# A change to a kernel

A Trainium2 kernel in raw Bass. Each change is traced through the code before it is run; then its result is given, and at the end why.

## The inputs

From the reference program:

~~~python
kernel_name = 'mk_prb_d2_jaxref_r8_1f216a'
~~~

The reference program's inputs, by name, type and shape:

~~~text
L0_attn_x: float32 [8, 512, 128]
L0_attn_Wq: float32 [128, 128]
L0_attn_Wk: float32 [128, 128]
L0_attn_Wv: float32 [128, 128]
L0_attn_Wproj: float32 [128, 128]
L0_attn_lambda_q1: float32 [4]
L0_attn_lambda_k1: float32 [4]
L0_attn_lambda_q2: float32 [4]
L0_attn_lambda_k2: float32 [4]
L0_ffn_weight: float32 [128, 128]
L0_ffn_bias: float32 [128]
L1_attn_Wq: float32 [128, 128]
L1_attn_Wk: float32 [128, 128]
L1_attn_Wv: float32 [128, 128]
L1_attn_Wo: float32 [128, 128]
L1_attn_bo: float32 [128]
L1_ffn_Wqkv: float32 [6, 128, 3072]
L1_ffn_q_scale: float32 [6, 64]
L1_ffn_k_scale: float32 [6, 64]
L1_ffn_Wo: float32 [6, 1024, 128]
L1_ffn_ln_g: float32 [6, 128]
L1_ffn_ln_b: float32 [6, 128]
L1_ffn_W1: float32 [6, 128, 682]
L1_ffn_b1: float32 [6, 682]
L1_ffn_W2: float32 [6, 341, 128]
L1_ffn_b2: float32 [6, 128]
~~~

## The kernel

This version passes the check below. Parts that the changes do not touch are left out, as marked.

~~~python
from contextlib import ExitStack
import itertools
import numpy as np
import concourse.bass as bass
from concourse import mybir
F32 = mybir.dt.float32
BF16 = mybir.dt.bfloat16
ALU = mybir.AluOpType
ACT = mybir.ActivationFunctionType
AX = mybir.AxisListType
P = 128
D = 128
B = 8
T = 512
# ... lines 15 to 17 left out
H = 16
# ... lines 19 to 21 left out
PAD = 32
GH = P // PAD
NG = H // GH
KS = 9 * HD
MROW = 96
RING = 4
# ... lines 28 to 30 left out
DH = 64
INNER = H * DH
WIN = 32
NW = P // WIN
DI = int(D * 4 * 2 / 3)
DCH = 3
DLAST = DI - 2 * P
LAMBDA_INIT = 0.8 - 0.6 * float(np.exp(-0.3 * 1))
# ... lines 39 to 45 stand in the diff
C_ALL = C_XP + 4 * NT * DH
def constants():
    c = np.zeros((P, C_ALL), np.float32)
    i = np.arange(P)
    c[:, C_ID:C_ID + P] = np.eye(P)
# ... lines 51 to 53 left out
    w, r = np.arange(P)[:, None] % WIN, np.arange(2 * WIN)[None, :] - WIN
# ... lines 55 to 72 left out
def program(nc, x, consts, wqkv0, wproj0, wff0, rows0, wqkv1, wo1, wqkv, wo, qkscale, w1, w2, cols, b2, out):
    with ExitStack() as outer:
        def sb(name, shape, dt=F32, ctx=outer):
            return ctx.enter_context(nc.sbuf_tensor(name, shape, dt))
        PS = outer.enter_context(nc.psum_tensor("PS", [P, 8, 512], F32))
        CT = sb("CT", [P, C_ALL])
# ... lines 79 to 84 stand in the diff
        XL = sb("XL", [P, B, SLOTS, D])
        scratch = nc.dram_tensor("scratch", (2, 2, 3, P, T), BF16, kind="Internal").ap()
# ... lines 87 to 90 left out
        def rsqrt(link, y, v, t):
            link(nc.vector.tensor_scalar(y.bitcast(I32), v.bitcast(I32), -0.5, float(0x5F3759DF), ALU.mult, ALU.add))
            for _ in range(3):
# ... lines 94 to 101 left out
        def phase(ctx):
            mine = used[:]
            used.clear()
            def clear():
                with nc.Block() as block:
                    @block.gpsimd
                    def _(pool):
# ... lines 109 to 112 left out
        def normalise_rows(block, src, sem, sums, sqs):
# ... lines 114 to 116 left out
            def _(dve):
# ... lines 118 to 142 left out
            def _(act):
# ... lines 144 to 153 left out
        with ExitStack() as ctx:
# ... lines 155 to 161 left out
            QT = sb("QT", [P, RING0, GH, T], BF16, ctx)
# ... lines 163 to 173 left out
            Y = sb("Y", [P, NT, D], F32, ctx)
            yt = sb("yt", [P, NT, GH, HV0], F32, ctx)
            rec = sb("rec", [P, NT, GH], F32, ctx)
            YT = sb("YT", [P, T], F32, ctx)
# ... lines 178 to 210 left out
            with ExitStack() as c2:
                def sem(name):
                    return scoped(c2, "a0_" + name)
# ... lines 214 to 218 left out
                s_og, s_yn, s_yt, s_ye = sem("sums_transposed"), sem("group_normal"), sem("y_transposed"), sem("yT_sbuf")
                s_xd, s_dt, s_de = sem("xd"), sem("xd_transposed"), sem("xdT_sbuf")
                s_wo, s_wb, s_ch, s_pc, s_vz = sem("projected"), sem("biased"), sem("dve_chain"), sem("pool_chain"), sem("v_pads")
# ... lines 222 to 224 left out
                s_msk, s_lam, s_exp, s_wqt, s_wft, s_wfe = (sem("masks_cast"), sem("lambda_product"), sem("lambda_exp"), sem("weights_quantised"),
                                                            sem("wT_psum"), sem("wT_sbuf"))
                block = phase(c2)
                GROUPS = B * NG
                PACK = 16 * 18
                scale = float(HD) ** -0.5
                rows = lambda g: slice(PAD * g, PAD * g + PAD)
# ... lines 232 to 240 stand in the diff
                def in_prep(b):
                    return 0 <= b + 2 < B
                def done(b):
                    return 1 <= b <= B
                @block.sync
                def _(sp):
                    xv = x.rearrange("b (t p) d -> p b t d", p=P)
                    for b in range(B):
                        sp.dma_start(X1[:, b * NT:b * NT + NT, :], xv[:, b]).then_inc(s_ld[b], 16)
                        if b == 0:
                            sp.dma_start(CT[:, :], consts).then_inc(s_ct, 16)
# ... lines 252 to 284 left out
                def _(pe):
                    held = [(s_vz, 2)]
                    def claim(sem_, count):
                        pe.wait_ge(*held[0])
                        held[0] = (sem_, count)
                    pe.wait_ge(s_ct, 16)
                    for b, j, k in steps:
# ... lines 292 to 338 left out
                        if done(b) and (j, k) == (1, 3):
                            pe.wait_ge(s_yn, NG * b)
                            claim(s_ye, b)
                            for i in range(NT):
                                ins = pe.transpose(PS[:, 7, cols_(i)], Y[:, i, :], ident)
                            ins.then_inc(s_yt, 1)
                        if done(b) and (j, k) == (2, 0):
                            pe.wait_ge(s_xd, b)
                            claim(s_de, b)
# ... lines 348 to 354 stand in the diff
                                pe.wait_ge(s_wfe, 1)
                                pe.wait_ge(s_cst, 5 * 16)
                            claim(s_wb, b)
                            for i in range(NT):
                                pe.matmul(PS[:, 7, cols_(i)], xdT[:, cols_(i)], WFT[:, :], start=True, stop=False)
                                ins = pe.matmul(PS[:, 7, cols_(i)], YT[:, cols_(i)], WP0[:, :], start=False, stop=True)
                            ins.then_inc(s_wo, 1)
                        if (b, j, k) == (0, 2, 2):
                            pe.wait_ge(s_wqt, 1)
                            claim(s_wfe, 1)
                            pe.transpose(PS[:, 7, 0:P], WF0[:, :], ident).then_inc(s_wft, 1)
# ... lines 366 to 373 left out
                def _(act):
# ... lines 375 to 423 left out
                def _(dve):
# ... lines 425 to 466 left out
                    def centred(i):
                        s = X1[:, i * NT:i * NT + NT, :]
                        dve.wait_ge(s_ld[i], 16)
                        link(dve.tensor_reduce(sums[:, 0, i, :], s, AX.X, ALU.add))
                        yield
                        link(dve.tensor_scalar(sums[:, 0, i, :], sums[:, 0, i, :], -1.0 / D, None, ALU.mult))
                        dve.tensor_tensor(XL[:, i, 1:SLOTS, :], s, wide(sums[:, 0, i, :]), ALU.add).then_inc(s_cen, 1)
                        yield
                    def summed(i):
                        dve.wait_ge(s_sqr, i + 1)
                        dve.tensor_reduce(sums[:, 1, i, :], sqs[:, i % 2, :, :], AX.X, ALU.add).then_inc(s_ss, 1)
                        yield
                    def scaled(lo, hi):
                        bs = slice(lo, hi)
                        dve.wait_ge(s_ss, hi)
                        link(dve.tensor_scalar(flat(bs, 1), flat(bs, 1), 1.0 / D, 1e-5, ALU.mult, ALU.add))
                        rsqrt(link, flat(bs, 2), flat(bs, 1), flat(bs, 3))
                        yield
                        dve.wait_ge(s_cen, hi)
                        for i in range(lo, hi):
                            o = XL[:, i, 1:SLOTS, :]
                            ins = dve.tensor_tensor(o, o, wide(sums[:, 2, i, :]), ALU.mult)
                            if i < 2 or i == hi - 1:
                                ins.then_inc(s_ln, 1)
                            yield
                    def constants_made():
                        dve.wait_ge(s_ct, 16)
                        dve.tensor_copy(identb[:, :], ident).then_inc(s_msk, 1)
                        dve.tensor_copy(winb[:, :, :].rearrange("p a r -> p (a r)"), CT[:, C_WIN:C_ROT]).then_inc(s_msk, 1)
                        dve.tensor_copy(trib[:, :], CT[:, C_TRI:C_TRI + P]).then_inc(s_msk, 1)
                        yield
                        dve.wait_ge(s_cst, 5 * 16)
                        dve.tensor_tensor(qa[:, 0:8], lamv[:, 0:8], lamv[:, 8:16], ALU.mult).then_inc(s_lam, 1)
                        dve.wait_ge(s_lam, 1)
                        dve.tensor_reduce(lam[:, 0:2], qa[:, 0:8].rearrange("p (a c) -> p a c", a=2), AX.X, ALU.add).then_inc(s_lam, 1)
                        dve.wait_ge(s_lam, 2)
                        yield
                    def weights_made():
                        for i, op in enumerate(quant_steps(WF0[:, :], WF0[:, :], 4)):
# ... lines 506 to 510 left out
                            yield
                        dve.wait_ge(s_exp, 1)
                        link(dve.tensor_tensor(lam[:, 4:5], lam[:, 3:4], lam[:, 2:3], ALU.subtract))
                        link(dve.tensor_scalar(lam[:, 5:6], lam[:, 4:5], -LAMBDA_INIT, None, ALU.add))
# ... lines 515 to 521 stand in the diff
                        if j == 0 and k == 0 and b == 0:
                            for _ in early:
# ... lines 524 to 526 left out
                        if k == 1 and 0 <= t - 2 < GROUPS:
                            outputs(t - 2)
                        if in_prep(b) and (j, k) in QKV:
                            i = QKV[j, k]
                            dve.wait_ge(s_qk, NT * n + i + 1)
                            if n >= 4:
                                dve.wait_ge(s_pv, NT * NG * (n - 3))
                            if n >= 2 and i == 0:
                                dve.wait_ge(s_ft, 2 * (n - 1))
                            dve.tensor_copy(V1[:, n % 4, i, :, 0:HV0], PS[:, 7, 2 * D:3 * D].rearrange("p (h e) -> p h e", e=HV0)).then_inc(s_qe, 1)
# ... lines 537 to 543 stand in the diff
                            dve.wait_ge(s_wb, b)
                            dve.tensor_tensor(X1[:, (b - 1) * NT:b * NT, :], X1[:, (b - 1) * NT:b * NT, :], pr[:, :, :], ALU.add)
# ... lines 546 to 548 left out
                        if (b, j, k) in FT:
                            m, a = FT[b, j, k]
                            dve.wait_ge(s_ft, 2 * m + a + 1)
                            if m:
# ... lines 553 to 559 stand in the diff
                            if j == 3 and k == 3:
                                for _ in work:
                                    pass
                @block.gpsimd
                def _(pool):
# ... lines 565 to 601 left out
        with ExitStack() as ctx:
            PT = sb("PT1", [P, 2, GH, NT, T], F32, ctx)
            QT = sb("QT1", [P, RING, GH, T], BF16, ctx)
# ... lines 605 to 614 left out
            Y = sb("Y1", [P, NT, D], F32, ctx)
            YT = sb("YT1", [P, T], F32, ctx)
# ... lines 617 to 619 left out
            with ExitStack() as c2:
                def sem(name):
                    return scoped(c2, name)
# ... lines 623 to 626 left out
                def _(pool):
                    pool.memset(MXS[:, :, :, :, :], 0.0).then_inc(s_v0, 1)
                    pool.wait_ge(s_v0, 1)
                    pool.memset(QT[MROW - PAD:MROW, :, :, :], 0.0).then_inc(s_v0, 1)
                    pool.wait_ge(s_v0, 2)
                    pool.memset(KT[MROW - PAD:MROW, :, :, :], 0.0).then_inc(s_v0, 1)
                    pool.wait_ge(s_v0, 3)
                    pool.memset(KT[MROW:P, :, :, :], 1.0)
                normalise_rows(block, X1, names, sums, sqs)
            with ExitStack() as c2:
# ... lines 637 to 642 stand in the diff
                s_pm, s_pe, s_rq, s_rk = sem("prep_matmul"), sem("prep_sbuf"), sem("q_parts"), sem("k_parts")
                s_wq, s_wk, s_pk = sem("q_written"), sem("k_written"), [sem(f"group_packed{i}") for i in range(RING)]
                s_yt, s_ye, s_wo, s_wb, s_bt = sem("y_transposed"), sem("yT_sbuf"), sem("projected"), sem("biased"), sem("batch_done")
                s_ch, s_pc = sem("dve_chain"), sem("pool_chain")
                block = phase(c2)
                GROUPS = B * NG
                TILES = NT * GH
# ... lines 650 to 653 left out
                rows = lambda g: slice(PAD * g, PAD * g + PAD)
# ... lines 655 to 665 left out
                def _(sp):
# ... lines 667 to 673 left out
                    def packed(s):
                        b, j = s // NG, s % NG
                        if s >= RING:
                            sp.wait_ge(s_sc, TILES * (s - RING + 1))
                        for op, to, done in ((0, QT, s_wq), (1, KT, s_wk)):
                            if j == 0:
                                sp.wait_ge(done, 48 * (b + 1))
                            for r in range(3):
                                for c in range(3):
                                    at = HD * (3 * r + c)
                                    src = scratch[b % 2, op, c if op == 0 else (r + c) % 3, j * GH * HD:(j + 1) * GH * HD]
                                    sp.dma_start(to[at:at + HD, s % RING, :, :],
                                                 src.rearrange("(h e) t -> e h t", e=HD)).then_inc(s_pk[s % RING], 16)
# ... lines 687 to 689 left out
                    for t in range(GROUPS):
                        if t % NG == 2 and t // NG + 1 < B:
                            written(t // NG + 1)
                        if t + 2 < GROUPS:
# ... lines 694 to 707 stand in the diff
                        elif item == V_:
                            for t in range(NT):
                                ins = pe.matmul(PS[:, 7, cols_(t)], xT[:, cols_(t)], W1q[:, 2 * D:3 * D], start=True, stop=True)
                        else:
                            if item == Q_:
                                pe.wait_ge(s_pe, NG * b + XT_ + 1)
# ... lines 714 to 718 left out
                    for t in range(SLOTS1):
                        b, j = t // NG, t % NG
                        for k in range(TILES):
                            if t < GROUPS and k % 2 == 0:
                                n = (TILES * t + k) // 2
                                g, it = k // NT, k % NT
                                if k == 0:
                                    pe.wait_ge(s_pk[t % RING], PACK * (t // RING + 1))
                                if n >= 2:
                                    pe.wait_ge(s_mx, n - 1)
                                for i in range(2):
                                    ins = pe.matmul(PS[:, 2 * (n % 2) + i, :], QT[0:KS, t % RING, g, cols_(it + i)], KT[0:KS, t % RING, g, :],
                                                    start=True, stop=True)
                                ins.then_inc(s_mp, 1)
# ... lines 733 to 746 stand in the diff
                                ins.then_inc(s_mt, 1)
                            if k in (1, 5, 9, 13) and 0 <= t - 2 < GROUPS:
                                s, kt = t - 2, k // 4
                                if kt == 0:
                                    if s % NG == 0:
                                        pe.wait_ge(s_pe, NG * (s // NG) + V_ + 1)
# ... lines 753 to 755 left out
                                pe.wait_ge(s_ex, TILES * s + GH * (kt + 1))
                                for g in range(GH):
                                    ins = pe.matmul(PS[rows(g), 6, :], V2[:, (s // NG) % 2, kt, GH * (s % NG) + g, :], PT[:, s % 2, g, kt, :],
                                                    start=(kt == 0), stop=(kt == NT - 1), skip_group_check=True)
# ... lines 760 to 766 stand in the diff
                            if prepared(t, k):
# ... lines 768 to 780 stand in the diff
                @block.scalar
                def _(act):
                    def prep(b, item):
                        n = NG * b + item + 1
                        act.wait_ge(s_pm, n)
                        if item == XT_:
                            ins = act.activation(xT[:, :], PS[:, 7, :], ACT.Copy)
# ... lines 788 to 795 left out
                        else:
                            if b >= 2:
                                act.wait_ge(s_pv, NT * NG * (b - 1))
                            ins = act.activation(V2[:, b % 2, :, :, 0:HD], PS[:, 7, :].rearrange("p (t h e) -> p t h e", t=NT, e=HD), ACT.Copy)
                        ins.then_inc(s_pe, 1)
                    for item in (XT_, Q_, K_, V_):
                        prep(0, item)
                    for t in range(SLOTS1):
                        b, j = t // NG, t % NG
                        for k in range(TILES):
                            m, s, kt, g = later(t, k)
                            if 0 <= m < GROUPS * TILES:
                                act.wait_ge(s_sc, m + 1)
                                if m % GH == 0 and s >= 2:
                                    act.wait_ge(s_pv, NT * (s - 2) + kt + 1)
                                act.activation(PT[:, s % 2, g, kt, :], PS[:, 4 + m % 2, :], ACT.Exp, scale=scale).then_inc(s_ex, 1)
                            if k == 0 and 0 <= t - 3 < GROUPS:
                                act.wait_ge(s_pv, NT * (t - 2))
# ... lines 814 to 821 stand in the diff
                                prep(*prepared(t, k))
                            if k == 15 and j == 2 and b >= 1:
                                act.wait_ge(s_yt, b)
                                if b >= 2:
                                    act.wait_ge(s_wo, b - 1)
                                act.activation(YT[:, :], PS[:, 7, :], ACT.Copy).then_inc(s_ye, 1)
                @block.vector
                def _(dve):
# ... lines 830 to 834 left out
                    def biased(b):
# ... lines 836 to 838 left out
                        dve.tensor_tensor(pr[:, :, :], PS[:, 7, :].rearrange("p (t d) -> p t d", d=D),
                                          bias1.unsqueeze(1).to_broadcast([P, NT, D]), ALU.add).then_inc(s_wb, 1)
                    for t in range(SLOTS1):
                        b, j = t // NG, t % NG
                        for k in range(0, TILES, 2):
                            if t < GROUPS:
                                m = (TILES * t + k) // 2
                                if k == 0 and t >= 2:
                                    dve.wait_ge(s_ms, t - 1)
# ... lines 848 to 853 stand in the diff
                                s = t - 3
                                dve.wait_ge(s_og, s + 1)
                                if s % NG == 0 and s:
                                    dve.wait_ge(s_yt, s // NG)
                                o = PS[:, 7, :].rearrange("p (t h e) -> p t h e", t=NT, h=GH)
                                link(dve.tensor_scalar(rec[:, :, :], o[:, :, :, HD], 1e-8, None, ALU.add))
                                link(dve.reciprocal(rec[:, :, :], rec[:, :, :]))
                                h0 = GH * (s % NG)
                                yo = Y[:, :, h0 * HD:(h0 + GH) * HD].rearrange("p t (h e) -> p t h e", e=HD)
                                rw = rec[:, :, :].unsqueeze(3).to_broadcast([P, NT, GH, HD])
                                dve.tensor_tensor(yo, o[:, :, :, 0:HD], rw, ALU.mult).then_inc(s_yn, 1)
                                dve.wait_ge(s_yn, s + 1)
                        if t < GROUPS:
                            dve.wait_ge(s_mx, TILES * (t + 1) // 2)
                            if t >= 2:
                                dve.wait_ge(s_mt, t - 1)
# ... lines 870 to 876 left out
                def _(pool):
# ... lines 878 to 906 left out
        with ExitStack() as ctx:
            WQ = sb("WQ", [P, 3 * INNER], F32, ctx)
# ... lines 909 to 920 left out
            Q = two("ls_q", [P, 2 * INNER])
            A = two("ls_a", [P, 2 * INNER])
            R = two("ls_r", [P, 2 * INNER])
            qT = sb("ls_qT", [P, H // 2, P], F32, ctx)
            kT = sb("ls_kT", [P, H // 2, WIN + T], F32, ctx)
            VT = two("ls_vt", [P, 2, H // 2, DH + 1])
# ... lines 927 to 934 left out
            SW, SQ = Q[0], R[0]
            XQ = [R[0][:, (2 + s) * T:(3 + s) * T].rearrange("p (t d) -> p t d", t=NT) for s in range(2)]
            PR, PRT = Q[1][:, 0:INNER], Q[1][:, INNER:]
            Y, YT = R[1][:, 0:INNER], R[1][:, INNER:]
            def sem(name):
                return scoped(ctx, name)
# ... lines 941 to 945 left out
            s_xl = sems("stream_new")
            s_xc, s_xt, s_xe = sem("rows_staged"), sem("rows_transposed"), sem("rowsT_sbuf")
            s_k, s_q, s_v = sem("k_psum"), sem("q_psum"), sem("v_psum")
            s_sqk, s_sqq, s_ve = sem("k_squares"), sem("q_squares"), sem("v_sbuf")
            s_vb = sems("v_windows")
            s_vo, s_po = sem("windows_open"), sem("values_open")
            s_ak, s_aq, s_bk, s_bq = sem("k_cos"), sem("q_cos"), sem("k_sin"), sem("q_sin")
            s_rdk, s_rdq, s_rs, s_nw = sem("k_norms"), sem("q_norms"), sem("rsqrt_first"), sem("rsqrt_steps")
# ... lines 954 to 957 left out
            s_yt, s_yte, s_w, s_res = sem("out_T"), sem("outT_sbuf"), sem("attn_out"), sem("attn_residual")
# ... lines 959 to 964 left out
            TILES = B * NT
            block = phase(ctx)
            def tiles(eng, begin, slot, stage, prep, lead=lambda front, back, order: None, head=None):
                def turn(g, j):
                    front = (g, j + 2) if j < 2 else (g + 1, j - 2)
                    mid = (g, j + 1) if j < 3 else (g + 1, 0)
                    return front + (g * NT + j + 2,), mid + (g * NT + j + 1,), (g, j, g * NT + j)
                def last(j):
                    front, mid, back = turn(B - 1, j)
# ... lines 974 to 993 left out
            def ahead(eng, layer):
                with loop(eng, 0, PAIRS - 1) as p:
                    layer(p, True)
                layer(PAIRS - 1, False)
# ... lines 998 to 1000 left out
            def banks(i, n=1):
                return PS[:, i:i + n, :].rearrange("p b n -> p (b n)")
# ... lines 1003 to 1008 stand in the diff
                with loop(sp, 0, DEPTH) as l:
                    sp.wait_ge(free_attn, l + 1)
                    sp.dma_start(WQ[:, :], wqkv[l]).then_inc(w_attn, 16)
# ... lines 1012 to 1043 left out
            def _(pool):
# ... lines 1045 to 1060 left out
                with loop(pool, 0, DEPTH) as l:
# ... lines 1062 to 1101 left out
                    with loop(pool, 0, PAIRS) as p:
                        m = l * PAIRS + p + 1
                        pool.wait_ge(w_ffn, l * 64 + 64)
                        for s in range(2):
                            pool.wait_ge(s_res, (l + 1) * TILES + 1)
                            pool.wait_ge(s_xl[s], m + PAIRS - 1)
                            pool.tensor_tensor(R[s][:, T:2 * T].rearrange("p (t d) -> p t d", t=NT), XL[:, p + s * PAIRS, 1:SLOTS, :],
                                               B2[:, :].unsqueeze(1).to_broadcast([P, NT, D]), ALU.add).then_inc(f_rb[s], 1)
            @block.tensor
            def _(pe):
                def shift(s, at, b, done):
# ... lines 1113 to 1115 left out
                    pe.matmul(o, CT[:, C_ED:C_ED + P], src[:, b, 0:NT, D // 2:D], start=False, stop=True).then_inc(done, 1)
# ... lines 1117 to 1121 left out
                pe.wait_ge(s_xl[0], PAIRS)
                pe.wait_ge(s_xl[1], PAIRS)
                rows_up(XL[:, 0, 1:SLOTS, :])
                with loop(pe, 0, DEPTH) as l:
                    def prep(b):
                        pe.wait_ge(s_xc, 16 * (l * (B - 1) + b))
# ... lines 1128 to 1134 stand in the diff
                            nf = l * TILES + nf + 1
                            rows = xsT[0][:, XO - 1 + ft * P:XO - 1 + ft * P + P]
                        if back:
                            b, t, n = back
                            n = l * TILES + n + 1
                        if back:
# ... lines 1141 to 1147 stand in the diff
                                    r = slice(a * DH, a * DH + DH)
                                    for w in range(NW):
                                        k0 = t * P + WIN * w
                                        ins = pe.matmul(banks(S_BANK[a])[WIN * w:WIN * w + WIN, i * 2 * WIN:(i + 1) * 2 * WIN],
                                                        qT[r, i, WIN * w:WIN * w + WIN], kT[r, i, k0:k0 + 2 * WIN],
# ... lines 1153 to 1155 left out
                        if front:
# ... lines 1157 to 1159 left out
                            if order == 3:
                                pe.wait_ge(s_res, nf - 2)
                            if order == 2 or ft == 2:
                                pe.wait_ge(s_ak, nf - 1)
                                pe.wait_ge(s_bk, nf - 1)
# ... lines 1165 to 1177 stand in the diff
                            fb, ft, nf = front
                            nf = l * TILES + nf + 1
                            rows = xsT[0][:, XO - 1 + ft * P:XO - 1 + ft * P + P]
# ... lines 1181 to 1186 left out
                        if order == 4:
                            pe.wait_ge(s_aq, (l + 1) * TILES)
                            pe.wait_ge(s_bq, (l + 1) * TILES)
                            for a in range(2):
                                pe.wait_ge(s_res, l * TILES + (a * PAIRS + 1) * NT + 1)
# ... lines 1192 to 1204 left out
                        if back:
                            if front:
                                pe.wait_ge(s_ak, nf)
                                pe.wait_ge(s_bk, nf)
# ... lines 1209 to 1211 left out
                            for i in range(H // 2):
                                for e in range(2):
                                    r = slice(e * DH, e * DH + DH)
                                    o, at = (banks(O_BANK[e]), i * (DH + 1)) if i < H // 2 - 1 else (banks(O_LAST[e]), 0)
                                    for w in range(NW):
                                        ins = pe.matmul(o[WIN * w:WIN * w + WIN, at:at + DH + 1], PRT[r, i * P + WIN * w:i * P + WIN * w + WIN],
# ... lines 1218 to 1232 stand in the diff
                            for i in range(H // 2):
                                c = i * P
# ... lines 1235 to 1242 stand in the diff
                    def ready(p):
                        for s in range(2):
                            pe.wait_ge(s_res, (l + 1) * TILES + 1)
                            pe.wait_ge(s_xl[s], l * PAIRS + p + PAIRS - 1)
                            shift(s, 0, p + s * PAIRS, f_sh[s])
                    def layer(p, more):
                        m = l * PAIRS + p + 1
# ... lines 1250 to 1281 left out
            def _(act):
                with loop(act, 0, DEPTH) as l:
# ... lines 1284 to 1287 left out
                    def slot(front, mid, back, order):
                        if front:
                            fb, ft, nf = front
                            nf, fq = l * TILES + nf + 1, ft % 2
# ... lines 1292 to 1297 left out
                        if front:
                            act.wait_ge(s_k, nf)
                            if order > 1:
                                act.wait_ge(s_rdk, nf - 1)
                            act.activation(SQ[:, INNER:], banks(K_BANK, 2), ACT.Square).then_inc(s_sqk, 1)
                        if order == 4:
                            for a in range(2):
                                act.wait_ge(f_sh[a], l * PAIRS + 1)
                                act.activation(xs[a][:, :, D // 2:D], banks(2 + a)[:, 0:NT * D // 2].rearrange("p (t d) -> p t d", t=NT), ACT.Copy).then_inc(f_xu[a], 1)
# ... lines 1307 to 1311 left out
                        if back:
                            for c in range(2):
                                act.wait_ge(s_pt, 2 * n - 1 + c)
                                act.activation(PRT[:, c * T:c * T + T], banks(PT_BANK[c]), ACT.Copy).then_inc(s_pte, 1)
                        if order == 4:
                            act.wait_ge(s_rdk, (l + 1) * TILES)
# ... lines 1318 to 1342 stand in the diff
                    tiles(act, lambda: prep(0), slot, lambda b: None, prep)
                    def ready(p):
                        m = l * PAIRS + p + 1
                        for s in range(2):
                            act.wait_ge(f_sh[s], m)
                            act.activation(xs[s][:, :, D // 2:D], bank(s, 0)[:, 0:NT * D // 2].rearrange("p (t d) -> p t d", t=NT), ACT.Copy).then_inc(f_xu[s], 1)
                        for s in range(2):
                            act.wait_ge(f_c[s], m)
                            act.activation(XQ[s], xs[s][:, :, :], ACT.Square).then_inc(f_sq[s], 1)
# ... lines 1352 to 1369 left out
            def _(dve):
                with loop(dve, 0, DEPTH) as l:
# ... lines 1372 to 1379 left out
                    def centred(p):
                        m = l * PAIRS + p + 1
                        kf[0] = 0
                        for s in range(2):
                            dve.wait_ge(f_xt[s], m)
                            flink(p, nc.vector.tensor_copy(xs[s][:, :, 0:D // 2], XL[:, p + s * PAIRS, 1:SLOTS, 0:D // 2]))
                        for s in range(2):
                            dve.wait_ge(f_xu[s], m)
                            flink(p, nc.vector.tensor_reduce(fs[:, 0, s, :], xs[s][:, :, :], AX.X, ALU.add))
                            flink(p, nc.vector.tensor_scalar(fs[:, 0, s, :], fs[:, 0, s, :], -1.0 / D, None, ALU.mult))
                            nc.vector.tensor_tensor(xs[s][:, :, :], xs[s][:, :, :], spread(fs[:, 0, s, :]), ALU.add).then_inc(f_c[s], 1)
                    def scaled(p):
                        m = l * PAIRS + p + 1
                        for s in range(2):
                            dve.wait_ge(f_sq[s], m)
                            ins = nc.vector.tensor_reduce(fs[:, 1, s, :], XQ[s], AX.X, ALU.add)
                        flink(p, ins)
                        f = lambda i: fs[:, i].rearrange("p s t -> p (s t)")
                        flink(p, nc.vector.tensor_scalar(f(1), f(1), 1.0 / D, 1e-5, ALU.mult, ALU.add))
                        rsqrt(lambda ins: flink(p, ins), f(2), f(1), f(3))
                        for s in range(2):
                            nc.vector.tensor_tensor(xs[s][:, :, :], xs[s][:, :, :], spread(fs[:, 2, s, :]), ALU.mult).then_inc(f_xn[s], 1)
                        assert kf[0] == NF, kf
                    def slot(front, mid, back, order):
                        if front:
                            fb, ft, nf = front
                            nf, fq = l * TILES + nf + 1, ft % 2
# ... lines 1407 to 1496 left out
        with ExitStack() as c2:
# ... lines 1498 to 1501 left out
            def _(dve):
# ... lines 1503 to 1506 left out
            def _(sp):
# ... lines 1508 to 1543 left out
~~~

## The check

Each version is built for the chip and then run in the instruction-level simulator with its race detector on. The run must end, and the outputs must be finite and agree with the reference within bounds. A version can fail by a data race, a semaphore race, a deadlock, NaN or inf, wrong values, a read of memory that it has not written, or a refusal by the build. The simulator fills memory that was never written with NaN and refuses most reads of bytes that still belong to an earlier tile.

## Change 1, to the kernel above

~~~diff
--- before.py
+++ after.py
@@ -39,7 +39,7 @@
 MAGIC = 1.5 * 2.0 ** 23
 PAIRS = B // 2
 XO = 48
-HEAD = 41
+HEAD = 45
 C_ID, C_SH, C_ED, C_TRI, C_WIN, C_WIN0 = 0, 128, 256, 384, 512, 576
 C_ROT = C_WIN0 + 2 * WIN
 C_XP = C_ROT + 2 * NT * HD
@@ -79,6 +79,7 @@
         ident = CT[:, C_ID:C_ID + P]
         identb = sb("identb", [P, P], BF16)
         winb = sb("winb", [P, 2, 2 * WIN], BF16)
+        selb = sb("selb", [P, P], BF16)
         trib = sb("trib", [P, P], BF16)
         spare = sb("spare", [P, 2])
         X1 = sb("X1", [P, B * NT, D])
@@ -232,9 +233,9 @@
                 cols_ = lambda t: slice(t * P, t * P + P)
                 at_, q0_ = (0, T, 2 * T, T + 3 * P), (0, P, 2 * P, 3 * P)
                 grid = lambda b, js: [(b, j, k) for j in js for k in range(GH)]
-                steps = grid(-2, (0, 1)) + grid(-1, (0, 1)) + grid(-2, (2, 3)) + [x for b in range(B + 1) for x in grid(b, range(NG))]
+                steps = (grid(-2, (0, 1)) + grid(-1, (0,)) + [(-2, 3, 0)] + grid(-1, (1,))[0:3] + [(-2, 3, 2)] + grid(-1, (1,))[3:] + grid(-2, (2,)) + [x for b in range(B + 1) for x in grid(b, range(NG))])
                 FT = {(b, 3, 2 * a): (b + 2, a) for b in range(-2, B - 2) if b != -1 for a in range(2)}
-                EARLY = ((-1, 0), (-1, 1), (-2, 2), (-2, 3))
+                EARLY = {(-2, 0): 1, (-2, 1): 1, (-1, 0): 2, (-1, 1): 2, (-2, 2): 6}
                 SQUARES = [(-2, 1), (-1, 0), (-1, 1)]
                 FT.update({(0, 0, a): (1, a) for a in range(2)})
                 QKV = {(0, 2): 0, (0, 3): 1, (1, 0): 2, (1, 2): 3}
@@ -348,7 +349,7 @@
                             for i in range(NT):
                                 ins = pe.transpose(PS[:, 7, cols_(i)], xd[:, i, :], ident)
                             ins.then_inc(s_dt, 1)
-                        if done(b) and (j, k) == (2, 2):
+                        if done(b) and (j, k) == (2, 3):
                             pe.wait_ge(s_ye, b)
                             pe.wait_ge(s_de, b)
                             if b == 1:
@@ -515,7 +516,7 @@
                         yield
                     early = itertools.chain(centred(2), centred(3), summed(2), centred(4), summed(3), centred(5), summed(4), centred(6), summed(5),
                                             centred(7), summed(6), summed(7), constants_made(), scaled(2, B), weights_made())
-                    for _ in itertools.chain(centred(0), centred(1), summed(0), scaled(0, 1), summed(1), scaled(1, 2)):
+                    for _ in itertools.chain(centred(0), summed(0), scaled(0, 1), centred(1), summed(1), scaled(1, 2)):
                         pass
                     for b, j, k in steps:
                         t, n = NG * b + j, b + 2
@@ -537,7 +538,7 @@
                             dve.tensor_copy(qks[:, n % 2, i, :], PS[:, 7, 0:2 * D]).then_inc(s_qe, 1)
                         if in_prep(b) and (j, k) == (1, 3):
                             normal(n)
-                        if done(b) and (j, k) == (2, 2):
+                        if done(b) and (j, k) == (2, 3):
                             dve.wait_ge(s_wo, b)
                             dve.tensor_tensor(pr[:, :, :], PS[:, 7, :].rearrange("p (t d) -> p t d", d=D),
                                               bias0.unsqueeze(1).to_broadcast([P, NT, D]), ALU.add).then_inc(s_wb, 1)
@@ -553,7 +554,7 @@
                                 dve.wait_ge((s_rq, s_rk)[a], 3 * m)
                             dve.tensor_copy((QR, KR)[a][:, :], PS[:, 7, :]).then_inc(s_fe, 1)
                         if b < 0:
-                            for _ in range(2 if (b, j) in EARLY else 1):
+                            for _ in range(EARLY.get((b, j), 0)):
                                 next(early, None)
                         if 0 <= b < B:
                             next(work, None)
@@ -637,6 +638,7 @@
                 def sem(name):
                     return scoped(c2, "a1_" + name)
                 s_mp, s_mx, s_ms = sem("scores_for_max"), sem("max_taken"), sem("max_parts")
+                s_md = sem("max_rows_dve")
                 s_mt, s_me, s_vz = sem("max_transposed"), sem("max_rows"), sem("v_pads")
                 s_sc, s_ex = sem("scores"), sem("exps")
                 s_pv, s_oe, s_og, s_yn = sem("values_summed"), sem("sums_sbuf"), sem("sums_transposed"), sem("group_normal")
@@ -694,14 +696,14 @@
                             packed(t + 2)
                 @block.tensor
                 def _(pe):
-                    held = [None]
-                    def claim(sem_, count):
-                        if held[0]:
-                            pe.wait_ge(*held[0])
-                        held[0] = (sem_, count)
+                    held = []
+                    def claim(*readers):
+                        for sem_, count in held:
+                            pe.wait_ge(sem_, count)
+                        held[:] = readers
                     def prep(b, item):
                         n = NG * b + item + 1
-                        claim(s_pe, n)
+                        claim((s_pe, n))
                         if item == XT_:
                             for t in range(NT):
                                 ins = pe.transpose(PS[:, 7, cols_(t)], XL[:, b, 1 + t, :], ident)
@@ -733,14 +735,14 @@
                             m, s, kt, g = later(t, k)
                             if 0 <= m < GROUPS * TILES:
                                 if kt == 0:
-                                    pe.wait_ge(s_me, GH * s + g + 1)
+                                    pe.wait_ge((s_me, s_md)[g // 2], GH // 2 * s + g % 2 + 1)
                                 if m >= 2:
                                     pe.wait_ge(s_ex, m - 1)
                                 pe.matmul(PS[:, 4 + m % 2, :], KT[0:MROW + 3, s % RING, g, cols_(kt)], QT[0:MROW + 3, s % RING, g, :],
                                           start=True, stop=True).then_inc(s_sc, 1)
                             if k == 3 and 0 <= t - 1 < GROUPS:
                                 pe.wait_ge(s_ms, t)
-                                claim(s_me, GH * t)
+                                claim((s_me, t * GH // 2), (s_md, t * GH // 2))
                                 for i in range(NT):
                                     ins = pe.matmul(PS[:, 7, cols_(i)], MXS[:, (t - 1) % 2, i, :, :].rearrange("p h k -> p (h k)"),
                                                     identb[:, :], start=True, stop=True)
@@ -760,7 +762,7 @@
                                 ins.then_inc(s_pv, 1)
                             if k == 8 and 0 <= t - 3 < GROUPS:
                                 pe.wait_ge(s_oe, t - 2)
-                                claim(s_yn, t - 2)
+                                claim((s_yn, t - 2))
                                 for i in range(NT):
                                     ins = pe.transpose(PS[:, 7, cols_(i)], OT[:, cols_(i)], ident)
                                 ins.then_inc(s_og, 1)
@@ -768,13 +770,13 @@
                                 prep(*prepared(t, k))
                             if k == 15 and j == 2 and b >= 1:
                                 pe.wait_ge(s_yn, NG * b)
-                                claim(s_ye, b)
+                                claim((s_ye, b))
                                 for i in range(NT):
                                     ins = pe.transpose(PS[:, 7, cols_(i)], Y[:, i, :], ident)
                                 ins.then_inc(s_yt, 1)
                             if k == 11 and j == 3 and b >= 1:
                                 pe.wait_ge(s_ye, b)
-                                claim(s_wb, b)
+                                claim((s_wb, b))
                                 for i in range(NT):
                                     ins = pe.matmul(PS[:, 7, cols_(i)], YT[:, cols_(i)], WO1[:, :], start=True, stop=True)
                                 ins.then_inc(s_wo, 1)
@@ -814,8 +816,8 @@
                                 if t >= 4:
                                     act.wait_ge(s_og, t - 3)
                                 act.activation(OT[:, :], PS[:, 6, :], ACT.Copy).then_inc(s_oe, 1)
-                            if 3 <= k < 3 + GH and 0 <= t - 1 < GROUPS:
-                                h = k - 3
+                            if k in (3, 5) and 0 <= t - 1 < GROUPS:
+                                h = (k - 3) // 2
                                 act.wait_ge(s_mt, t)
                                 act.activation(QT[MROW:MROW + 3, (t - 1) % RING, h, :], PS[PAD * h:PAD * h + 3, 7, :], ACT.Copy).then_inc(s_me, 1)
                             if prepared(t, k):
@@ -848,6 +850,10 @@
                                 dve.wait_ge(s_mp, m + 1)
                                 dve.tensor_reduce(mxs[:, t % 2, k // NT, k % NT:k % NT + 2], PS[:, 2 * (m % 2):2 * (m % 2) + 2, :],
                                                   AX.X, ALU.max, negate=True).then_inc(s_mx, 1)
+                            if k == 4 and 0 <= t - 1 < GROUPS:
+                                dve.wait_ge(s_mt, t)
+                                for h in range(GH // 2, GH):
+                                    dve.tensor_copy(QT[MROW:MROW + 3, (t - 1) % RING, h, :], PS[PAD * h:PAD * h + 3, 7, :]).then_inc(s_md, 1)
                             if k == 12 and j == 3 and b >= 1:
                                 biased(b - 1)
                             if k == 8 and 0 <= t - 3 < GROUPS:
@@ -1003,6 +1009,7 @@
             def windows(l, b, t):
                 return 16 * 2 * (NW + 1) * (l * TILES // 2 + b * NT // 2 + t // 2 + 1)
             K_BANK, Q_BANK, V_BANK, KT_BANK, QT_BANK, Y_BANK = 0, 2, 2, 6, 6, 0
+            V_EARLY = 4
             S_BANK, PT_BANK, O_BANK, O_LAST, W_BANK, X_BANK = (6, 7), (4, 5), (0, 1), (4, 5), 0, 1
             @block.sync
             def _(sp):
@@ -1128,7 +1135,6 @@
                         rows_up(xs[0])
                     def begin():
                         pe.wait_ge(s_xl[0], (l + 1) * PAIRS)
-                        pe.wait_ge(s_xl[1], (l + 1) * PAIRS)
                     def lead(front, back, order):
                         if front:
                             fb, ft, nf = front
@@ -1141,7 +1147,8 @@
                             pe.wait_ge(s_qte, n)
                             pe.wait_ge(s_kte, n)
                             for a in range(2):
-                                pe.matmul(banks(S_BANK[a]), identb[:, :], winb[:, 0 if t else 1, :].unsqueeze(1).to_broadcast([P, H // 2, 2 * WIN]),
+                                r = slice(a * DH, a * DH + DH)
+                                pe.matmul(banks(S_BANK[a]), selb[r, :], winb[r, 0 if t else 1, :].unsqueeze(1).to_broadcast([DH, H // 2, 2 * WIN]),
                                           start=True, stop=False)
                             for i in range(H // 2):
                                 for a in range(2):
@@ -1165,13 +1172,15 @@
                             for c in range(2):
                                 ins = pe.matmul(banks(K_BANK + c), rows, WQ[:, INNER + c * 512:INNER + c * 512 + 512], start=True, stop=True)
                             ins.then_inc(s_k, 1)
-                        if front:
-                            if order > 1:
+                        if front and order > 1:
+                            if order == 2:
+                                pe.wait_ge(s_ve, nf - 1)
+                            else:
                                 pe.wait_ge(s_aq, nf - 1)
                                 pe.wait_ge(s_bq, nf - 1)
                             wv = WQ[:, 2 * INNER:].rearrange("p (i e a d) -> p e a i d", e=2, a=2, d=DH)
                             for e in range(2):
-                                ins = pe.matmul(banks(V_BANK + e), rows, wv[:, e], start=True, stop=True)
+                                ins = pe.matmul(banks((V_BANK if order > 2 else V_EARLY) + e), rows, wv[:, e], start=True, stop=True)
                             ins.then_inc(s_v, 1)
                     def slot(front, mid, back, order):
                         if front:
@@ -1218,15 +1227,26 @@
                                                         VB[q][r, w, i, :], start=True, stop=True)
                             ins.then_inc(s_o, 1)
                         if front:
-                            pe.wait_ge(s_ve, nf)
+                            if order == 2:
+                                pe.wait_ge(s_aq, nf - 1)
+                                pe.wait_ge(s_bq, nf - 1)
+                            if order > 1:
+                                pe.wait_ge(s_ve, nf)
                             for c in range(2):
                                 ins = pe.matmul(banks(Q_BANK + c), rows, WQ[:, c * 512:c * 512 + 512], start=True, stop=True)
                             ins.then_inc(s_q, 1)
+                            if order == 1:
+                                pe.wait_ge(s_xl[1], (l + 1) * PAIRS)
+                                wv = WQ[:, 2 * INNER:].rearrange("p (i e a d) -> p e a i d", e=2, a=2, d=DH)
+                                for e in range(2):
+                                    ins = pe.matmul(banks(V_EARLY + e), rows, wv[:, e], start=True, stop=True)
+                                ins.then_inc(s_v, 1)
                         if back:
                             pe.wait_ge(s_y, n)
-                            for i in range(INNER // P):
-                                ins = pe.transpose(banks(Y_BANK, 2)[:, i * P:i * P + P], Y[:, i * P:i * P + P], ident)
-                            ins.then_inc(s_yt, 1)
+                            for c in range(2):
+                                for i in range(c * 4, c * 4 + 4):
+                                    ins = pe.transpose(banks(Y_BANK, 2)[:, i * P:i * P + P], Y[:, i * P:i * P + P], ident)
+                                ins.then_inc(s_yt, 1)
                         if mid:
                             pe.wait_ge(s_kte, nm)
                             pe.wait_ge(s_nq, nm)
@@ -1235,8 +1255,10 @@
                                 ins = pe.transpose(banks(QT_BANK, 2)[:, i * P:i * P + P], A[mq][:, c:c + P], ident)
                             ins.then_inc(s_qt, 1)
                         if back:
-                            pe.wait_ge(s_yte, n)
+                            pe.wait_ge(s_yte, 2 * n - 1)
                             for i in range(INNER // P):
+                                if i == 4:
+                                    pe.wait_ge(s_yte, 2 * n)
                                 ins = pe.matmul(banks(W_BANK)[:, 0:D], YT[:, i * P:i * P + P], WO[:, i, :], start=(i == 0), stop=(i == INNER // P - 1))
                             ins.then_inc(s_w, 1)
                     tiles(pe, begin, slot, lambda b: None, prep, lead, HEAD)
@@ -1318,25 +1340,29 @@
                             for a in range(2):
                                 act.wait_ge(f_c[a], l * PAIRS + 1)
                                 act.activation(XQ[a], xs[a][:, :, :], ACT.Square).then_inc(f_sq[a], 1)
+                        if front and order == 1:
+                            act.wait_ge(s_q, nf)
+                            act.activation(SQ[:, 0:INNER], banks(Q_BANK, 2), ACT.Square).then_inc(s_sqq, 1)
                         if front:
                             act.wait_ge(s_v, nf)
                             if order > 1:
                                 act.wait_ge(s_vb[1 - fq], windows(l, fb, ft - 1))
                             if order > 2:
                                 act.wait_ge(s_vb[fq], windows(l, fb, ft - 2))
-                            act.activation(VT[fq][:, :, :, 0:DH], PS[:, V_BANK:V_BANK + 2, :].rearrange("p e (i d) -> p e i d", d=DH), ACT.Copy).then_inc(s_ve, 1)
+                            v0 = V_BANK if order > 2 else V_EARLY
+                            act.activation(VT[fq][:, :, :, 0:DH], PS[:, v0:v0 + 2, :].rearrange("p e (i d) -> p e i d", d=DH), ACT.Copy).then_inc(s_ve, 1)
                         if mid:
                             act.wait_ge(s_kt, nm)
                             k0 = WIN + mt * P
                             act.activation(kT[:, :, k0:k0 + P], banks(KT_BANK, 2).rearrange("p (i n) -> p i n", n=P), ACT.Copy).then_inc(s_kte, 1)
-                        if front:
+                        if front and order > 1:
                             act.wait_ge(s_q, nf)
-                            if order > 1:
-                                act.wait_ge(s_rdq, nf - 1)
+                            act.wait_ge(s_rdq, nf - 1)
                             act.activation(SQ[:, 0:INNER], banks(Q_BANK, 2), ACT.Square).then_inc(s_sqq, 1)
                         if back:
-                            act.wait_ge(s_yt, n)
-                            act.activation(YT, banks(Y_BANK, 2), ACT.Copy).then_inc(s_yte, 1)
+                            for c in range(2):
+                                act.wait_ge(s_yt, 2 * n - 1 + c)
+                                act.activation(YT[:, c * T:c * T + T], banks(Y_BANK + c), ACT.Copy).then_inc(s_yte, 1)
                         if mid:
                             act.wait_ge(s_qt, nm)
                             act.activation(qT[:, :, :].rearrange("p i n -> p (i n)"), banks(QT_BANK, 2), ACT.Copy).then_inc(s_qte, 1)
~~~

### Trace

1. The hunks, in order.
- `HEAD` goes from 41 to 45, a count handed to `tiles` for PE.
- A new tensor `selb` [P, P] BF16 is declared in the outer stack (256 bytes per partition).
- `steps` is reordered in the first attention, and `EARLY` becomes a dict of rates.
- The block-0 projection on PE and its bias on DVE move from (2, 2) to (2, 3), bank 7, `s_wo`/`s_wb`.
- The prologue chain of DVE is reordered, and the early rate changes.
- The second attention gains `s_md`. `claim` takes several readers. The max rows are split between ACT (h = 0, 1, `s_me`) and DVE (h = 2, 3, `s_md`), from bank 7 into `QT[96:99]`.
- The window attention gains `V_EARLY = 4`. The `s_xl[1]` wait moves. The mask matmul becomes `selb[r, :]` by `winb[r, ...]`. V and Q at orders 1 and 2 are rearranged. `s_yt`/`s_yte` now count two per tile.

2. The first attention. The new `steps` runs (-2,0), (-2,1), (-1,0), then (-2,3,0), (-1,1,0..2), (-2,3,2), (-1,1,3), then (-2,2), then the main grid. The dropped steps are (-2,3,1) and (-2,3,3). `FT` has keys (-2,3,0) and (-2,3,2), and both stay. `QKV` keys lie at j = 0 and 1 and all stay: (-2,0,2), (-2,0,3), (-2,1,0), (-2,1,2), and the same at -1. `normal(0)` at (-2,1,3) still precedes (-2,3,0). PE and DVE print the same guards, so the uses of bank 7 keep a common order. Which semaphores PE waits for before an `FT` transpose stands in lines left out.

3. Rates of `early`: 4 + 4 + 8 + 8 + 24 = 48 calls, then a full drain at (0,0,0) by `for _ in early`. The centred and summed items take 12 + 6 = 18 calls; the first half of `constants_made` is call 19. Calls made by the end of (-1,0) number 16, so call 19 comes at (-1,1,1), after (-2,3,0). Could the `FT` transpose need `identb` before then? `QR` and `KR` are copied from fp32 `PS[:, 7, :]`, but the transpose lines are left out, so no finding rests here. The prologue puts `scaled(0, 1)` before `centred(1)`. `scaled(0, 1)` waits `s_ss >= 1`, given by `summed(0)`, and `s_cen >= 1`, given by `centred(0)`. Both precede it.

4. The move to (2, 3). PE claims bank 7 with `claim(s_wb, b)` and DVE waits `s_wo` at the same step. At (0, 2, 2) only the weight transpose claims the bank. No `QKV` key has j = 2, so no printed use of bank 7 sits between on one engine and not on the other.

5. `s_md`. Group s makes two `s_me` increments (h = 0, 1) and two `s_md` (h = 2, 3). PE waits for `2 * s + g % 2 + 1` on the semaphore chosen by `g // 2`. For s = 0: g = 0 waits 1, g = 1 waits 2, g = 2 waits `s_md` 1, g = 3 waits `s_md` 2. At s = 31 the last target is 64, and the total of each is 64. The claim targets `t * GH // 2` give 2t, which is t groups by two. These agree.

6. Can ACT and DVE collide in bank 7? ACT reads partitions 0-2 and 32-34; DVE reads 64-66 and 96-98. The Trainium skill's PSUM page says different quadrants of one bank may be accessed at once. PE's next use waits for both readers through `held`. DVE's new write needs the old readers of `QT[96:99, (t-1) % 4]` to be done: those are the scores of group t-5. DVE waits `s_mt >= t`, raised by PE after those matmuls, and the TensorE page says matmuls complete in program order. DVE reaches k = 4 after a reduce needing `s_mp` of k = 4 at most, which PE issues after its k = 3 block; that block waits `s_ms >= t`, raised from maxima of group t-1, already taken at the end of DVE's previous slot. No cycle appears in the printed lines.

7. The window attention, Y path. PE transposes four blocks per half and increments `s_yt` twice per tile; ACT waits `2 * n - 1` and `2 * n`. PE waits `s_yte` at `2 * n - 1` and, at i = 4, `2 * n`. First tile: 1, 2 and 1, 2. The projection writes bank 0 after ACT has copied bank 0, while ACT may still read bank 1. These are different banks, so nothing collides.

8. V and Q at the start. Order 1: PE writes Q to banks 2-3, then V to banks 4-5, and ACT squares Q first, then copies V from `v0 = V_EARLY`. Order 2: `lead` waits `s_ve >= nf - 1` before V goes into banks 4-5 again, and Q then waits `s_aq`, `s_bq` of nf - 1, since banks 2-3 still held the earlier Q. Order 3 and later: V goes back to banks 2-3 and waits `s_aq`/`s_bq`. ACT selects the same bank by the same test. `V_EARLY` at order 2 meets `PT_BANK` only in slots with `back`; the schedule lines are left out, but each V is drained before a later tile passes `s_ve`.

9. The mask matmul. Its lines are `r = slice(a * DH, a * DH + DH)` and `pe.matmul(banks(S_BANK[a]), selb[r, :], winb[r, 0 if t else 1, :]...`. Shapes: stationary [64, 128], moving [64, 8, 64] = 512 columns, output one bank. Both operands start at 0 or 64, so the tile is legal. The later score matmuls accumulate on it.

10. Who writes `selb`? The declaration `selb = sb("selb", [P, P], BF16)` is new, so no unchanged line, printed or left out, can name it and still have worked in the kernel that passed. Within the diff `selb` occurs twice: the declaration and this matmul read. `constants_made` writes `identb`, `winb` and `trib`, and no `selb`. No DMA, memset or copy in any hunk targets it.

11. Could another name cover those bytes? `selb` is entered in `outer`, which stays open to the end, so it has its own bytes next to `winb` and `trib`, and writes to `identb` or `winb` do not land there. The read of `selb[0:64, :]` is therefore a read of memory that was never written, in the first tile with a `back` stage of layer 0. It does not depend on the schedule. The simulator holds NaN there, and the matmul reads all of `selb[r, :]`, so the fault cannot remain hidden in an unused lane.

12. Weighing. The counts of steps 5, 7 and 8 agree, and step 3 leaves one unseen dependency that is not counted as a fault. The certain fault is step 11: the stationary operand of the mask matmul has no writer. It is met in the window attention, after both earlier attentions. The forecast is a failure by a read of never-written memory.

Verdict before the run: it reads memory that it has not written, or goes out of bounds (chance of passing: 3 in 100).

### Result

The version read memory that it had not written, or went out of bounds.

~~~text
RuntimeError: Attempt to read data for sbuf tensor selb (id: 9) accessed memory that's uninitialized
~~~

## Trying a fix

Steps 10 and 11 of the trace found this fault. The message's `selb` (id: 9) is the stationary operand `selb[r, :]` of the mask matmul, declared without a writer. A repair must give each 64-row half one 1 per output column; `constants_made` already builds the neighbouring masks.

~~~diff
--- before.py
+++ after.py
@@ -493,4 +493,6 @@
                     def constants_made():
                         dve.wait_ge(s_ct, 16)
+                        dve.tensor_tensor(selb[:, :].rearrange("p (a m) -> p a m", a=2), ident[:, 0:DH].unsqueeze(1).to_broadcast([P, 2, DH]),
+                                          ident[:, DH:P].unsqueeze(1).to_broadcast([P, 2, DH]), ALU.add)
                         dve.tensor_copy(identb[:, :], ident).then_inc(s_msk, 1)
                         dve.tensor_copy(winb[:, :, :].rearrange("p a r -> p (a r)"), CT[:, C_WIN:C_ROT]).then_inc(s_msk, 1)
~~~

The sum puts a 1 wherever row and column agree modulo 64, so each half of `selb` picks one `winb` row with the same index modulo `WIN`; the mask rows likely repeat at that period. No tensor or semaphore count is added, and `s_ct` guards the input. The write precedes the window attention by two attentions. The remaining risk is a hidden fault in the reordered V, Q and `s_xl[1]` waits, which the run may not have reached. Chance of passing: 77 in 100.

The patched version passed the check.

The run confirms that the read of unwritten `selb` is gone and the outputs stay in bounds; the patched version was not run on a chip. The patch cures that read and gives up no overlap. The repeat of the mask rows is a guess at left-out lines. If `winb[:, 1, :]` differs between windows, its rows need mending too. "by two attentions" is false: the write lies inside the first, so one whole attention follows.

## Why change 1 failed

The deciding rule is the check's: a matmul's read of an operand that the version has not written fails. Before the change `identb[:, :]`, which DVE writes with a copy of `ident`, stood in this place and gave every output row its own row of `winb`.

Results on a chip would be wrong too: by the Trainium skill's TensorE page the output is `lhsT.T @ rhs`, so leftover bytes would enter the scores.

The trace in hindsight. The forecast before the run of change 1 was right. Steps 10 and 11 decided it.

Step 2 is false in "PE and DVE print the same guards": the `QKV` and `FT` guards of PE are in left-out lines; the `(2, 3)` guard is printed on both. The 48 calls of step 3 and the target 64 of step 5 recount correctly.

Step 6 rests on `later` and the raiser of `s_ms`, both left out. Step 8 rests on the left-out schedule and omits `O_LAST`, also (4, 5). Step 9 checked shapes but not which `winb` rows each half selects.

The results settle the missing writer. The patched version keeps the lines behind the doubts of steps 2, 3, 6 and 8 and passes, so in the simulator they brought no failure. The doubt of step 9 stays open. With the patch, output row m reads row m % 64 of `winb` for a = 0 and row 64 + m % 64 for a = 1. That equals the old mask only if the rows repeat every 64. At t = 0 the mask comes from `C_WIN0`, and if its first 32 rows are special, as the name suggests, some windows get the wrong one. Outputs within bounds do not exclude that.

To carry over. When a change declares a new on-chip tensor and swaps it in as a matmul operand, find the instruction that writes those bytes before the first read. If the operand is also cut in partition halves, check that each half of both operands holds the rows it now needs.
